# Carrying the first two chunks' loads and one-hot blocks across iterations of the ten-step L1 loop

A Trainium2 kernel in raw Bass, reviewed for correctness before it was run.

## The reference

~~~python
import numpy as np
import jax
import jax.numpy as jnp
def _softmax(x, axis=-1):
    return jax.nn.softmax(x, axis=axis)
def _gelu(x):
    return jax.nn.gelu(x, approximate=True)
def _silu(x):
    return jax.nn.silu(x)
def _sigmoid(x):
    return jax.nn.sigmoid(x)
def _layernorm(x, axis=-1, eps=1e-05):
    m = jnp.mean(x, axis=axis, keepdims=True)
    v = jnp.var(x, axis=axis, keepdims=True)
    return (x - m) / jnp.sqrt(v + eps)
def _scatter_add(tgt, idx, src, axis=0):
    return tgt.at[idx].add(src)
def _segment_sum(src, seg, n):
    return jax.ops.segment_sum(src, seg, n)
kernel_name = 'mk_gnn_resnorm_d4_gnn_r32_98088c'
def setup_inputs(seed: int=0):
    np.random.seed(seed)
    _w = jnp.asarray
    def _rec_inputs():
        import jax
        import jax.numpy as jnp
        _gk = jax.random.key(seed)
        x = -0.0005121 + 1.001 * jax.random.normal(jax.random.fold_in(_gk, 1), (3125, 32), jnp.float32)
        src = jax.random.randint(jax.random.fold_in(_gk, 2), (100000,), 0, 3125, jnp.int32)
        dst = jax.random.randint(jax.random.fold_in(_gk, 3), (100000,), 0, 3125, jnp.int32)
        _o = jnp.argsort(dst, stable=True)
        src = src[_o]
        dst = dst[_o]
        edge_attr_4 = 0.000398945 + 1.00003 * jax.random.normal(jax.random.fold_in(_gk, 12), (100000, 4), jnp.float32)
        edge_weight = jax.random.uniform(jax.random.fold_in(_gk, 14), (100000,), jnp.float32, 0.0, 1)
        return (x, src, dst, edge_attr_4, edge_weight)
    x, src, dst, edge_attr_4, edge_weight = _rec_inputs()
    def _L0_gnn_setup():
        import jax, jax.numpy as jnp
        import numpy as np
        N_NODES = 3125
        N_EDGES = 50000
        D_FEAT = 32
        key = jax.random.key(seed)
        k1, k2, k3 = jax.random.split(key, 3)
        features = jax.random.normal(k1, (N_NODES, D_FEAT), dtype=jnp.float32)
        src = jax.random.randint(k2, (N_EDGES,), 0, N_NODES, dtype=jnp.int64)
        dst = jax.random.randint(k3, (N_EDGES,), 0, N_NODES, dtype=jnp.int64)
        return {'features': features, 'src': src, 'dst': dst}
    _L0_gnn_all = _L0_gnn_setup()
    _L0_gnn_in = {k: v for k, v in _L0_gnn_all.items() if k in ()}
    del _L0_gnn_all
    def _L1_gnn_setup():
        import jax, jax.numpy as jnp
        import numpy as np
        N_NODES = 3125
        N_EDGES = 50000
        C = 32
        key = jax.random.key(seed)
        k1, k2, k3, k4 = jax.random.split(key, 4)
        signal = jax.random.normal(k1, (N_NODES, C), dtype=jnp.float32)
        weights = jax.random.uniform(k2, (N_EDGES,), dtype=jnp.float32)
        edge_src = jax.random.randint(k3, (N_EDGES,), 0, N_NODES)
        edge_dst = jax.random.randint(k4, (N_EDGES,), 0, N_NODES)
        return {'signal': signal, 'weights': weights, 'edge_src': edge_src, 'edge_dst': edge_dst, 'itr': 10}
    _L1_gnn_all = _L1_gnn_setup()
    _L1_gnn_in = {k: v for k, v in _L1_gnn_all.items() if k in ()}
    del _L1_gnn_all
    def _L2_gnn_setup():
        import jax, jax.numpy as jnp
        import numpy as np
        N = 3125
        E = 50000
        D = 32
        L = 3
        def _gcn_norm(edge_index, edge_weight, n):
            loop = jnp.arange(n)
            src = jnp.concatenate([edge_index[0], loop])
            dst = jnp.concatenate([edge_index[1], loop])
            w = jnp.concatenate([edge_weight, jnp.ones((n,), edge_weight.dtype)])
            deg = jax.ops.segment_sum(w, dst, num_segments=n)
            dinv = jnp.where(deg > 0, jax.lax.rsqrt(deg), jnp.zeros_like(deg))
            return (src, dst, dinv[src] * w * dinv[dst])
        key = jax.random.key(seed)
        ks = jax.random.split(key, 6)
        X = jax.random.normal(ks[0], (N, D), jnp.float32)
        edge_index = jax.random.randint(ks[1], (2, E), 0, N)
        edge_weight = jax.random.uniform(ks[2], (E,), jnp.float32)
        conv_w = jax.random.normal(ks[3], (L, 8, D, D), jnp.float32) * np.float32(1.0 / np.sqrt(D))
        conv_b = jnp.zeros((L, 8, D), jnp.float32)
        wc = jax.random.normal(ks[4], (L, 3, D), jnp.float32) * np.float32(0.1)
        bg = jnp.zeros((L, 4, D), jnp.float32)
        return dict(X=X, edge_index=edge_index, edge_weight=edge_weight, conv_w=conv_w, conv_b=conv_b, wc=wc, bg=bg)
    _L2_gnn_all = _L2_gnn_setup()
    _L2_gnn_in = {k: v for k, v in _L2_gnn_all.items() if k in ('conv_w', 'conv_b', 'wc', 'bg')}
    del _L2_gnn_all
    def _L3_gnn_setup():
        import jax, jax.numpy as jnp
        import numpy as np
        N_NODES = 3125
        N_EDGES = 50000
        IN_DIM = 32
        HID = 64
        OUT_DIM = 32
        EDGE_DIM = 4
        key = jax.random.key(seed)
        ks = jax.random.split(key, 12)
        x = jax.random.normal(ks[0], (N_NODES, IN_DIM), dtype=jnp.float32)
        edge_index = jax.random.randint(ks[1], (2, N_EDGES), 0, N_NODES, dtype=jnp.int32)
        edge_attr = jax.random.normal(ks[2], (N_EDGES, EDGE_DIM), dtype=jnp.float32)
        def lin(k, fan_in, fan_out):
            kw, kb = jax.random.split(k)
            bound = 1.0 / np.sqrt(fan_in)
            W = jax.random.uniform(kw, (fan_in, fan_out), minval=-bound, maxval=bound, dtype=jnp.float32)
            b = jax.random.uniform(kb, (fan_out,), minval=-bound, maxval=bound, dtype=jnp.float32)
            return (W, b)
        W1, b1 = lin(ks[3], 2 * IN_DIM, HID)
        W2, b2 = lin(ks[4], HID, 2 * HID)
        W3, b3 = lin(ks[5], 2 * HID, HID)
        W4, b4 = lin(ks[6], HID, OUT_DIM)
        return {'x': x, 'edge_index': edge_index, 'edge_attr': edge_attr, 'W1': W1, 'b1': b1, 'W2': W2, 'b2': b2, 'W3': W3, 'b3': b3, 'W4': W4, 'b4': b4}
    _L3_gnn_all = _L3_gnn_setup()
    _L3_gnn_in = {k: v for k, v in _L3_gnn_all.items() if k in ('W1', 'b1', 'W2', 'b2', 'W3', 'b3', 'W4', 'b4')}
    del _L3_gnn_all
    return {'x': x, 'src': src, 'dst': dst, 'edge_attr_4': edge_attr_4, 'edge_weight': edge_weight, 'L2_gnn_conv_w': _L2_gnn_in['conv_w'], 'L2_gnn_conv_b': _L2_gnn_in['conv_b'], 'L2_gnn_wc': _L2_gnn_in['wc'], 'L2_gnn_bg': _L2_gnn_in['bg'], 'L3_gnn_W1': _L3_gnn_in['W1'], 'L3_gnn_b1': _L3_gnn_in['b1'], 'L3_gnn_W2': _L3_gnn_in['W2'], 'L3_gnn_b2': _L3_gnn_in['b2'], 'L3_gnn_W3': _L3_gnn_in['W3'], 'L3_gnn_b3': _L3_gnn_in['b3'], 'L3_gnn_W4': _L3_gnn_in['W4'], 'L3_gnn_b4': _L3_gnn_in['b4']}
def reference(x, src, dst, edge_attr_4, edge_weight, L2_gnn_conv_w, L2_gnn_conv_b, L2_gnn_wc, L2_gnn_bg, L3_gnn_W1, L3_gnn_b1, L3_gnn_W2, L3_gnn_b2, L3_gnn_W3, L3_gnn_b3, L3_gnn_W4, L3_gnn_b4):
    import jax
    import jax.numpy as jnp
    def _L0_gnn_ref(features, src, dst):
        import jax, jax.numpy as jnp
        import numpy as np
        N_NODES = 3125
        N_EDGES = 50000
        D_FEAT = 32
        messages = features[src]
        h = jax.ops.segment_sum(messages, dst, num_segments=N_NODES)
        return h
    def _L1_gnn_ref(signal, weights, edge_src, edge_dst, itr):
        import jax, jax.numpy as jnp
        import numpy as np
        N_NODES = 3125
        N_EDGES = 50000
        C = 32
        n = signal.shape[0]
        sqrt_w = jnp.sqrt(weights)[:, None]
        def step(f, _):
            up = jnp.maximum(f[edge_dst] - f[edge_src], 0.0) * sqrt_w
            inf_norm = jax.ops.segment_max(up, edge_src, num_segments=n)
            inf_norm = jnp.maximum(inf_norm, 0.0)
            return (f + inf_norm, None)
        out, _ = jax.lax.scan(step, signal, None, length=itr)
        return out
    def _L2_gnn_ref(X, edge_index, edge_weight, conv_w, conv_b, wc, bg):
        import jax, jax.numpy as jnp
        import numpy as np
        N = 3125
        E = 50000
        D = 32
        L = 3
        def _gcn_norm(edge_index, edge_weight, n):
            loop = jnp.arange(n)
            src = jnp.concatenate([edge_index[0], loop])
            dst = jnp.concatenate([edge_index[1], loop])
            w = jnp.concatenate([edge_weight, jnp.ones((n,), edge_weight.dtype)])
            deg = jax.ops.segment_sum(w, dst, num_segments=n)
            dinv = jnp.where(deg > 0, jax.lax.rsqrt(deg), jnp.zeros_like(deg))
            return (src, dst, dinv[src] * w * dinv[dst])
        n = X.shape[0]
        src, dst, nw = _gcn_norm(edge_index, edge_weight, n)
        def gcn(x, W, b):
            xw = x @ W
            agg = jax.ops.segment_sum(nw[:, None] * xw[src], dst, num_segments=n)
            return agg + b
        out = X
        for l in range(conv_w.shape[0]):
            x = out
            H = jnp.zeros((n, conv_w.shape[-1]), x.dtype)
            C = jnp.zeros_like(H)
            Wl, bl = (conv_w[l], conv_b[l])
            I = jax.nn.sigmoid(gcn(x, Wl[0], bl[0]) + gcn(H, Wl[1], bl[1]) + wc[l, 0] * C + bg[l, 0])
            F = jax.nn.sigmoid(gcn(x, Wl[2], bl[2]) + gcn(H, Wl[3], bl[3]) + wc[l, 1] * C + bg[l, 1])
            T = jnp.tanh(gcn(x, Wl[4], bl[4]) + gcn(H, Wl[5], bl[5]) + bg[l, 2])
            C = F * C + I * T
            O = jax.nn.sigmoid(gcn(x, Wl[6], bl[6]) + gcn(H, Wl[7], bl[7]) + wc[l, 2] * C + bg[l, 3])
            out = O * jnp.tanh(C)
        return out
    def _L3_gnn_ref(x, edge_index, edge_attr, W1, b1, W2, b2, W3, b3, W4, b4):
        import jax, jax.numpy as jnp
        import numpy as np
        N_NODES = 3125
        N_EDGES = 50000
        IN_DIM = 32
        HID = 64
        OUT_DIM = 32
        EDGE_DIM = 4
        j_idx = edge_index[0]
        i_idx = edge_index[1]
        x_j = x[j_idx]
        x_i = x[i_idx]
        msg = jnp.concatenate([x_i, x_j - x_i], axis=-1)
        h = jax.nn.relu(msg @ W1 + b1)
        h = jax.nn.relu(h @ W2 + b2)
        h = jax.nn.relu(h @ W3 + b3)
        m = h @ W4 + b4
        s = jax.ops.segment_sum(m, i_idx, num_segments=N_NODES)
        cnt = jax.ops.segment_sum(jnp.ones((m.shape[0],), m.dtype), i_idx, num_segments=N_NODES)
        return s / jnp.maximum(cnt, 1.0)[:, None]
    edge_index = jnp.stack([src, dst])
    x = _layernorm(x + _L0_gnn_ref(x, src, dst), axis=-1)
    x = _layernorm(x + _L1_gnn_ref(x, edge_weight, src, dst, 10), axis=-1)
    x = _layernorm(x + _L2_gnn_ref(x, edge_index, edge_weight, L2_gnn_conv_w, L2_gnn_conv_b, L2_gnn_wc, L2_gnn_bg), axis=-1)
    x = _layernorm(x + _L3_gnn_ref(x, edge_index, edge_attr_4, L3_gnn_W1, L3_gnn_b1, L3_gnn_W2, L3_gnn_b2, L3_gnn_W3, L3_gnn_b3, L3_gnn_W4, L3_gnn_b4), axis=-1)
    return x
_drawn_inputs = setup_inputs
def setup_inputs(seed=0):
    import zlib
    import numpy as np
    out = dict(_drawn_inputs(seed))
    spreads = {'L2_gnn_conv_b': (0.0, 0.1), 'L2_gnn_bg': (0.0, 0.416)}
    factors = {'edge_weight': 8.0,
     'L2_gnn_conv_w': 5.475,
     'L2_gnn_wc': 8.0,
     'L3_gnn_W1': 2.986,
     'L3_gnn_b1': 8.0,
     'L3_gnn_b2': 5.636,
     'L3_gnn_b3': 2.822}
    for name, (base, spread) in spreads.items():
        noise = np.random.default_rng([zlib.crc32(name.encode()), seed]).standard_normal(out[name].shape)
        drawn = base * np.exp(spread * noise) if base else spread * noise
        out[name] = jnp.asarray(drawn.astype(out[name].dtype))
    for name, factor in factors.items():
        out[name] = (out[name] * factor).astype(out[name].dtype)
    return out
~~~

## The kernel before

This version passed the check below.

Parts that the change does not touch are left out, as marked.

~~~python
from contextlib import ExitStack, contextmanager
import concourse.bass as bass
from concourse import mybir
F32, I32, U32, BF16 = mybir.dt.float32, mybir.dt.int32, mybir.dt.uint32, mybir.dt.bfloat16
I16, U8 = mybir.dt.int16, mybir.dt.uint8
ALU, ACT, AX = mybir.AluOpType, mybir.ActivationFunctionType, mybir.AxisListType
N, E, D = 3125, 100000, 32
P = 128
HI = -(-N // P)
NPAD = HI * P
RUN = -(-(N + E) // P)
DMA_TILES, HOT_TILES = 21, 16
CT = DMA_TILES + HOT_TILES
SETS = (DMA_TILES, DMA_TILES, DMA_TILES - HOT_TILES)
CHUNKS = -(-(RUN + 1) // CT)
COLS = CHUNKS * CT
HOT = HOT_TILES * P
BANK = 512
HOT_BANKS = HOT // BANK
RING, ACT_RING = 8, 3
ACT_BLOCKS = (8, 16, 24)
DVE_BLOCKS = tuple(b for b in range(HI) if b not in ACT_BLOCKS)
SPLIT = 3 * D
EP, EF = 125, 800
SORT = 1024
LOG_F, LOG_N = 10, 17
ID_BITS = 17
ID_MASK = (1 << ID_BITS) - 1
KEY_BIAS = 64
EPS = 1e-5
HID = 64
assert ACT_BLOCKS[-1] == HI - 1 and CHUNKS % 2 == 0
assert EP * EF == E and HOT_TILES * D == BANK and HOT == HOT_BANKS * BANK
DST_BLOCKS = 5
DST_GROUPS = HI // DST_BLOCKS
DST_NODES = DST_BLOCKS * P
BUCKETS = DST_GROUPS * HI
FILLS = BUCKETS + 3 * DST_GROUPS
TILE, QUADS, STEPS1 = BANK, 4, 58
SUBS = TILE // P
TILES = QUADS * STEPS1
SLOTS = TILES * TILE
PER = SLOTS // P
CHUNK = QUADS * TILE
FILLER = BUCKETS * P + KEY_BIAS
TABLE_BLOCKS = HI
INFO = 8
# ... lines 48 to 52 left out
BUCKET_ORDER = sorted(range(BUCKETS), key=expected_step)
LAST_TILES = RUN + 1 - (CHUNKS - 1) * CT
LAST_BANKS = 2
LAST_HOT_END = DMA_TILES + LAST_BANKS * BANK // P
def banks_of(sets, k):
    return LAST_BANKS if k == len(sets) * CHUNKS - 1 else HOT_BANKS
ONE_SHARE, TWO_SHARES, MLP_SHARE = (SETS[1], CT), (SETS[2], CT), (SETS[1], SETS[1] + BANK // P)
# ... lines 60 to 64 left out
def program(nc, x, src, dst, edge_weight, conv_w, conv_b, wc, bg, W1, b1, W2, b2, W3, b3, W4, b4, out):
    ctx = ExitStack()
    keys_dram = nc.dram_tensor("keys_dram", [2, P, SORT], I32, kind="Internal").ap()
    sorted_dram = nc.dram_tensor("sorted_dram", [2, P * SORT], I32, kind="Internal").ap()
    slot_dst_dram = nc.dram_tensor("slot_dst_dram", [SLOTS], I16, kind="Internal").ap()
    slot_src_dram = nc.dram_tensor("slot_src_dram", [SLOTS], I16, kind="Internal").ap()
    slot_weight_dram = nc.dram_tensor("slot_weight_dram", [SLOTS], F32, kind="Internal").ap()
    slot_inside_dram = nc.dram_tensor("slot_inside_dram", [SLOTS], U8, kind="Internal").ap()
    source_dram = nc.dram_tensor("source_dram", [STEPS1, P, CHUNK], BF16, kind="Internal").ap()
    best_dram = nc.dram_tensor("best_dram", [SLOTS + 1, D], F32, kind="Internal").ap()
    def quads_of(rows, k):
        return rows.rearrange("(q k s) -> k q s", q=QUADS, k=STEPS1)[k]
    edges_dram = [nc.dram_tensor(f"edges_dram{o}", [E + 1, 2], I32, kind="Internal").ap() for o in range(2)]
    table_dram = nc.dram_tensor("table_dram", [NPAD, D], F32, kind="Internal").ap()
    scan_dram = nc.dram_tensor("scan_dram", [P * COLS, D], F32, kind="Internal").ap()
    scan_rows = scan_dram.rearrange("(p t) c -> p t c", p=P)
    hot_index_dram = nc.dram_tensor("hot_index_dram", [len(SETS), CHUNKS * HOT_TILES, P], I16, kind="Internal").ap()
    table_nodes = table_dram.rearrange("(h p) c -> p h c", p=P)
    @contextmanager
    def phase(*names):
        with ExitStack() as own:
            sems = [own.enter_context(nc.semaphore(n)) for n in names]
# ... lines 87 to 90 left out
            for num, after in zip(nums, nums[1:] + [None]):
                if after != num + 1:
                    nc.gpsimd.dma_reset(range(first, num + 1))
                    nc.all_engine_barrier(sems_to_clear=range(first, num + 1))
                    first = after
    def chain(engine, sem):
        count = [0]
        def link(instruction):
            count[0] += 1
            instruction.then_inc(sem, 1)
            engine.wait_ge(sem, count[0])
        return link
    with ctx:
        def sb(name, shape, dt=F32, stack=ctx):
            return stack.enter_context(nc.sbuf_tensor(name, shape, dt))
# ... lines 106 to 132 left out
        def split_rows(link, of, cols=slice(0, HI)):
            left, of = spare[:, cols, :], of[:, cols, :]
            V = nc.vector
# ... lines 136 to 212 left out
        HOTS = CHUNKS * HOT_TILES
        HOT_PARTS = [(b, min(P, HOTS - b * P)) for b in range(-(-HOTS // P))]
# ... lines 215 to 218 left out
        def read_records(dve, link, o, sets, got, tmp, tmp2, hot_cols, hot_rows, hot_t, cols_ready, cols_turned, index_ready):
            V = nc.vector
# ... lines 221 to 234 left out
            V.drain().then_inc(index_ready, 1)
        def turn_hot_index(pe, count, hot_cols, hot_t, cols_ready, cols_turned):
            pe.wait_ge(cols_ready, 1)
            for i in range(count):
# ... lines 239 to 247 left out
        with ExitStack() as own:
# ... lines 249 to 251 left out
            turned = own.enter_context(nc.psum_tensor("turned", [P, SORT], F32))
# ... lines 253 to 381 left out
            EB = 20
# ... lines 383 to 402 left out
            hist = own.enter_context(nc.psum_tensor("hist", [P, BANK], F32))
            sums = own.enter_context(nc.psum_tensor("sums", [P, BANK], F32))
            full_t = own.enter_context(nc.psum_tensor("full_t", [P, BANK], F32))
            hot_t = [own.enter_context(nc.psum_tensor(f"hot_t{i}", [P, BANK], F32)) for i in range(2)]
            with phase("sort_in", "turn_ready", "turned_done", "copied", "keys_out", "keys_in0", "keys_in1", "ends_loaded", "const_done", "vec",
# ... lines 408 to 419 left out
                def _(sp):
# ... lines 421 to 434 left out
                    sp.dma_start(before_key[1:P, :], sorted_dram[0, PER - 1:SLOTS - 1].rearrange("(p t) -> p t", p=P - 1)).then_inc(keys_in0, 16)
                    sp.dma_start(sub_key[:, :].unsqueeze(2), sorted_dram[0:1, 0:SLOTS].rearrange("o (j s) -> o j s", s=P)[:, :, 0:1], allow_slow_non_contiguous=True).then_inc(keys_in0, 16)
                    for q in range(QUADS - 1):
                        at = (q + 1) * STEPS1 * TILE - 1
                        sp.dma_start(cross_key[:, q:q + 1], sorted_dram[0, at:at + 1].partition_broadcast(P)).then_inc(keys_in0, 16)
                    sp.wait_ge(slots_ready, 1)
                    sp.dma_start(slot_src_dram.rearrange("(p t) -> p t", p=P), slot_src[:, :]).then_inc(slots_out, 16)
                    sp.dma_start(slot_inside_dram.rearrange("(p t) -> p t", p=P), slot_inside[:, :]).then_inc(slots_out, 16)
                    sp.wait_ge(slots_out, 32)
                    store_hot_index(sp, (1, 2), hot_rows, index_ready, index_out)
# ... lines 445 to 495 left out
                def _(dve):
                    link = chain(dve, vec)
                    V = nc.vector
# ... lines 499 to 724 left out
        BY_SRC, BY_DST = 0, 1
        LAST = RUN - (CHUNKS - 1) * CT
# ... lines 727 to 730 left out
        def layer_norm(dve, link, norm_ready, norm_root, count, to, of):
            V = nc.vector
# ... lines 733 to 739 left out
            V.drain().then_inc(norm_ready, 1)
            dve.wait_ge(norm_root, count)
            link(V.reciprocal(stat[:, 3, :], stat[:, 2, :]))
            link(V.tensor_tensor(to, to, stat[:, 3, :].unsqueeze(2).broadcast_to([P, HI, D]), ALU.mult))
        def root(act, norm_ready, norm_root, count):
            act.wait_ge(norm_ready, count)
            act.activation(stat[:, 2, :], stat[:, 1, :], ACT.Sqrt).then_inc(norm_root, 1)
        def gather_chunk(pool, o, k, chunk_in, used, share):
# ... lines 748 to 755 left out
        def gather_chunks(pool, o, chunk_in, used, share):
            for k in range(CHUNKS):
                gather_chunk(pool, o, k, chunk_in, used, share)
            for i in range(2):
                pool.wait_ge(chunk_in[i], dmas_until(CHUNKS - 2 + i, share))
        def hot_blocks(dve, sets, k, part, index_rows, hot, hot_index_in, hot_ready, hot_used):
            if index_count(sets, k):
                dve.wait_ge(hot_index_in[k % 2], index_count(sets, k))
            w = banks_of(sets, k) * BANK
            for i in part:
# ... lines 766 to 768 left out
                nc.vector.tensor_scalar(hot[n % RING][:, 0:w], index_rows[k % 2][:, 0:w], node_f[:, DVE_BLOCKS[i]:DVE_BLOCKS[i] + 1],
                                        None, ALU.is_equal).then_inc(hot_ready, 1)
        def act_hot_block(act, sets, n, index_rows, far, act_hot, hot_index_in, far_ready, act_hot_ready, act_hot_used, acc_done):
            k, i = divmod(n, len(ACT_BLOCKS))
# ... lines 773 to 800 left out
        def load_first_index(sp, s, index_rows, hot_index_in, hot_ready, act_hot_ready):
            sp.wait_ge(hot_ready, CHUNKS * len(DVE_BLOCKS))
            sp.wait_ge(act_hot_ready, CHUNKS * len(ACT_BLOCKS))
            sp.dma_start(index_rows[0][:, :], hot_index_of(s, 0)).then_inc(hot_index_in[0], 16)
        def multiply_hot(pe, sets, hot, act_hot, acc, moved, summed, hot_ready, hot_used, act_hot_ready, act_hot_used, acc_done, acc_moved, sum_done, row_ready):
            def sum_up(k):
                for j in range(banks_of(sets, k)):
# ... lines 808 to 886 left out
        def join_runs(dve, link, o, op, turned, last_turned, joined_ready):
            V = nc.vector
# ... lines 889 to 892 left out
        def fix_ends(dve, link, op, turned, last_turned, fix_in, fix_ready):
# ... lines 894 to 896 left out
            nc.vector.drain().then_inc(fix_ready, 1)
        def gather_ends(pool, o, table, stored, count, fix_in, fix_ready, ends_in_):
            for s in stored:
                pool.wait_ge(s, count)
            row = bass.IndirectOffsetOnAxis(ap=fix_row[o][:, :], axis=0)
            pool.indirect_dma_start(fix[:, :], None, table, row).then_inc(fix_in, 16)
# ... lines 903 to 909 left out
            for sem in ends_in_:
                pool.wait_ge(sem, 16 * per)
        def carry(link, k, tile, before):
            if k:
# ... lines 914 to 916 left out
        def spread_own_rows(link, k, o, value):
            V = nc.vector
# ... lines 919 to 938 left out
        COMMON = ("chunk_in0", "chunk_in1", "used", "vec", "result_ready", "staged_ready", "stored0", "stored1",
                  "last_ready", "last_turned", "joined_ready", "fix_in", "fix_ready", "ends_in",
                  "rows_ready", "table_in", "norm_ready", "norm_root")
        HOTS_ = ("hot_index_in0", "hot_index_in1", "hot_ready", "hot_used", "far_ready", "act_hot_ready", "act_hot_used",
                 "acc_done", "acc_moved", "sum_done", "row_ready")
        FIRST_PART, SECOND_PART = range(0, 16), range(16, len(DVE_BLOCKS))
        def sum_chunk(dve, link, k, factor, chunk_in, row_ready, used, share=ONE_SHARE, shares=1):
            V = nc.vector
# ... lines 947 to 950 left out
        with ExitStack() as hots:
            chunk_buffers(hots, 1)
            hot_buffers(hots, 1)
            with ExitStack() as own:
                acc = [own.enter_context(nc.psum_tensor(f"acc0_{i}", [P, BANK], F32)) for i in range(7)]
                summed = own.enter_context(nc.psum_tensor("summed0", [P, BANK], F32))
                with phase(*COMMON, *HOTS_, "got_done") as (
# ... lines 958 to 961 left out
                    SHARES = (2, 1)
                    RECORDS = -(-PER // CHUNKS)
# ... lines 964 to 992 left out
                    def _(dve):
                        link = chain(dve, vec)
                        for m in range(len(SHARES) * CHUNKS + 1):
# ... lines 996 to 1001 left out
                            if m < len(SHARES) * CHUNKS:
                                hot_blocks(dve, SHARES, m, SECOND_PART, index_rows, hot, hot_index_in, hot_ready, hot_used)
                            if whole_chunk:
                                scan_value(dve, link, c, BY_DST, ALU.add, staged_ready, result_ready)
# ... lines 1006 to 1013 left out
        with ExitStack() as own:
            index_rows = [sb(f"dst_rows{i}", [P, QUADS, TILE], I16, own) for i in range(2)]
            source = [sb(f"source{i}", [P, CHUNK], BF16, own) for i in range(3)]
            factor = [sb(f"factor{i}", [P, TILE], F32, own) for i in range(3)]
            joined = [sb(f"joined{i}", [P, TILE], U8, own) for i in range(3)]
            hot = [[sb(f"dst_hot{i}_{b}", [P, CHUNK], BF16, own) for b in range(DST_BLOCKS)] for i in range(2)]
            moved = [sb(f"parts_out{i}", [SPLIT, 2 * TILE], BF16, own) for i in range(2 * QUADS)]
            risen = sb("risen", [P, TILE], F32, own)
            best = [sb(f"best{i}", [P, TILE], F32, own) for i in range(2)]
            best_out = [sb(f"best_out{i}", [P, TILE], F32, own) for i in range(3)]
            group_best = sb("group_best", [P, DST_GROUPS, HI, D], F32, own)
            cross_best = sb("cross_best", [P, HI, D], F32, own)
            pick = sb("pick", [P, QUADS - 1, P], F32, own)
            acc = [own.enter_context(nc.psum_tensor(f"acc1_{i}", [P, 2 * TILE], F32)) for i in range(3)]
            rise = [own.enter_context(nc.psum_tensor(f"rise{i}", [P, TILE], F32)) for i in range(2)]
            with ExitStack() as early:
# ... lines 1030 to 1032 left out
                with phase("vec", "root_ready", "root_done", "slots_ready", "slots_out", "src_in0", "src_in1", "made", "made_out0", "made_out1", "made_out2") as (
# ... lines 1034 to 1036 left out
                    def _(pool):
                        pool.iota(pick[:, 0, :], [[0, P]], base=0, channel_multiplier=1,
                                  allow_small_or_imprecise_dtypes=True).then_inc(root_ready, 1)
                    @block.sync
                    def _(sp):
                        for k in range(STEPS1 + 2):
                            if k < STEPS1:
                                if k >= 2:
                                    sp.wait_ge(made, k - 1)
                                sp.dma_start(index_rows[k % 2][:, :, :], quads_of(slot_src_dram, k).partition_broadcast(P)).then_inc(src_in[k % 2], 16)
                            if k >= 2:
                                c = k - 2
                                sp.wait_ge(made, c + 1)
                                sp.dma_start(source_dram[c], source[c % 3][:, :]).then_inc(made_out[c % 3], 16)
                        sp.wait_ge(slots_ready, 2)
                        sp.dma_start(slot_dst_dram.rearrange("(p t) -> p t", p=P), slot_dst[:, :]).then_inc(slots_out, 16)
                        sp.dma_start(slot_weight_dram.rearrange("(p t) -> p t", p=P), slot_weight[:, :]).then_inc(slots_out, 16)
                        sp.wait_ge(slots_out, 32)
                        for i in range(3):
                            sp.wait_ge(made_out[i], 16 * len(range(i, STEPS1, 3)))
                    @block.scalar
                    def _(act):
# ... lines 1059 to 1061 left out
                    def _(dve):
                        link = chain(dve, vec)
                        V = nc.vector
# ... lines 1065 to 1074 left out
                        for q in range(QUADS - 1, -1, -1):
                            if q < QUADS - 1:
                                at = float(q * D + D - 1)
                                link(V.tensor_scalar(pick[:, q, :], pick[:, 0, :], at, None, ALU.is_equal))
                        for k in range(STEPS1):
                            dve.wait_ge(src_in[k % 2], 16 * (k // 2 + 1))
                            if k >= 3:
                                dve.wait_ge(made_out[k % 3], 16 * (k // 3))
                            V.tensor_scalar(source[k % 3][:, :], index_rows[k % 2][:, :, :].rearrange("p q s -> p (q s)"), node_f[:, 0:1],
                                            None, ALU.is_equal).then_inc(made, 1)
            GROUPS = 5
            GROUP = HI // GROUPS
            with nc.Fori(0, 10):
                with phase("vec", "index_in0", "index_in1", "source_in0", "source_in1", "source_in2", "factor_in0", "factor_in1", "factor_in2",
                           "hot_ready", "tile_done", "tile_moved", "chunk_done", "sum_done", "risen_ready", "best_ready", "turned_ready",
                           "stored0", "stored1", "stored2", "landed", "complete", "picked", "ends_in") as (
                        block, vec, index_in0, index_in1, source_in0, source_in1, source_in2, factor_in0, factor_in1, factor_in2,
                        hot_ready, tile_done, tile_moved, chunk_done, sum_done, risen_ready, best_ready, turned_ready,
                        stored0, stored1, stored2, landed, complete, picked, ends_in):
                    index_in, source_in = (index_in0, index_in1), (source_in0, source_in1, source_in2)
                    factor_in, stored = (factor_in0, factor_in1, factor_in2), (stored0, stored1, stored2)
                    LAST1 = STEPS1 - 1
                    @block.sync
                    def _(sp):
                        def load_index(k):
                            sp.dma_start(index_rows[k % 2][:, :, :], quads_of(slot_dst_dram, k).partition_broadcast(P)).then_inc(index_in[k % 2], 16)
                        def load_source(k):
                            sp.dma_start(source[k % 3][:, :], source_dram[k]).then_inc(source_in[k % 3], 16)
                        def load_factor(k):
                            sp.dma_start(factor[k % 3][:, :], quads_of(slot_weight_dram, k).unsqueeze(1).broadcast_to([QUADS, D, TILE])).then_inc(factor_in[k % 3], 16)
                            sp.dma_start(joined[k % 3][:, :], quads_of(slot_inside_dram, k).unsqueeze(1).broadcast_to([QUADS, D, TILE])).then_inc(factor_in[k % 3], 16)
                        def pass_landed(c):
                            sp.wait_ge(stored[c % 3], 16 * (c // 3 + 1))
                            sp.sem_inc(landed, 1)
                        for k in range(2):
                            load_index(k)
                            load_source(k)
                            load_factor(k)
                        for k in range(STEPS1 + 2):
                            if k + 2 < STEPS1:
                                sp.wait_ge(hot_ready, (k + 1) * DST_BLOCKS)
                                load_index(k + 2)
                                if k:
                                    sp.wait_ge(chunk_done, k)
                                load_source(k + 2)
                            if 2 <= k + 1 < STEPS1:
                                if k >= 2:
                                    sp.wait_ge(best_ready, k - 1)
                                load_factor(k + 1)
                            if k >= 2:
                                c = k - 2
                                sp.wait_ge(turned_ready, c + 1)
                                if c:
                                    pass_landed(c - 1)
                                sp.dma_start(best_dram[c * CHUNK:(c + 1) * CHUNK, :].rearrange("(p s) c -> p (s c)", p=P),
                                             best_out[c % 3][:, :]).then_inc(stored[c % 3], 16)
                        pass_landed(LAST1)
                    @block.gpsimd
                    def _(pool):
                        for i in BUCKET_ORDER:
                            steps_of = pool.value_load(bucket_steps[0:1, i:i + 1], min_val=1, max_val=STEPS1)
                            pool.wait_ge(landed, steps_of)
                            pool.sem_inc(complete, 1)
                            g, h = divmod(i, HI)
                            pool.indirect_dma_start(group_best[:, g, h, :], None, best_dram,
                                                    bass.IndirectOffsetOnAxis(ap=best_row[:, i:i + 1], axis=0)).then_inc(ends_in, 16)
                        pool.wait_ge(ends_in, 16 * BUCKETS)
                    @block.tensor
                    def _(pe):
                        table = parts[:, :, :, :].rearrange("p b s c -> p (b s c)")
                        def find_blocks(n):
                            k, q = divmod(n, QUADS)
                            spots = [pe.alloc_register(f"spot{n}_{j}") for j in range(1 + SUBS)]
                            pe.load(spots, tile_info[0:1, q * STEPS1 + k, 0:1 + SUBS])
                            at = [pe.snap(r, donate=True, min_val=0, max_val=(HI - (1 if j else DST_BLOCKS)) * P) for j, r in enumerate(spots)]
                            blocks = ([table[:, b * P:][:, bass.ds(at[0], P)] for b in range(DST_BLOCKS)]
                                      + [table[:, bass.ds(a, P)] for a in at[1:]])
                            for block in blocks:
                                pe.lower_ap(block, for_matmul_weights=True)
                            return blocks
                        def gather(k, q, blocks):
                            n = k * QUADS + q
                            if n >= 3:
                                pe.wait_ge(tile_moved, n - 2)
                            for b in range(DST_BLOCKS):
                                if not q:
                                    pe.wait_ge(hot_ready, k * DST_BLOCKS + b + 1)
                                nc.tensor.matmul(acc[n % 3][:, 0:TILE], blocks[b],
                                                 hot[k % 2][b][:, q * TILE:(q + 1) * TILE], start=(b == 0), stop=(b == DST_BLOCKS - 1))
                            ahead = find_blocks(n + 1) if n + 1 < TILES else None
                            if not q:
                                pe.wait_ge(source_in[k % 3], 16 * (k // 3 + 1))
                            for j in range(SUBS):
                                at = q * TILE + j * P
                                last = nc.tensor.matmul(acc[n % 3][:, TILE + j * P:TILE + (j + 1) * P],
                                                        blocks[DST_BLOCKS + j],
                                                        source[k % 3][:, at:at + P], start=True, stop=True)
                            last.then_inc(tile_done, 1)
                            return ahead
                        def sum_up(k):
                            if k >= 2:
                                pe.wait_ge(risen_ready, k - 1)
                            for sign, of in enumerate((sum_parts, minus_parts)):
                                for q in range(QUADS):
                                    n = k * QUADS + q
                                    pe.wait_ge(tile_moved, n + 1)
                                    last = nc.tensor.matmul(rise[k % 2][q * D:(q + 1) * D, :], of[:, :], moved[n % (2 * QUADS)][:, sign * TILE:(sign + 1) * TILE],
                                                            start=(sign == 0), stop=(sign == 1))
                            last.then_inc(sum_done, 1)
                        blocks = find_blocks(0)
                        for k in range(STEPS1):
                            for q in range(QUADS):
                                blocks = gather(k, q, blocks)
                                if q == 1 and k:
                                    sum_up(k - 1)
                            nc.tensor.drain().then_inc(chunk_done, 1)
                        sum_up(LAST1)
                        pe.wait_ge(turned_ready, STEPS1)
                        for q in range(QUADS - 1):
                            last = nc.tensor.matmul(rise[STEPS1 % 2][:, q * D:(q + 1) * D], pick[:, q, :], best_out[LAST1 % 3][:, TILE - D:TILE], start=True, stop=True)
                        last.then_inc(picked, 1)
                    @block.scalar
                    def _(act):
                        for n in range(TILES):
                            act.wait_ge(tile_done, n + 1)
                            if n >= 2 * QUADS:
                                act.wait_ge(sum_done, n // QUADS - 1)
                            act.activation(moved[n % (2 * QUADS)][:, :], acc[n % 3][0:SPLIT, :], ACT.Copy).then_inc(tile_moved, 1)
                    @block.vector
                    def _(dve):
                        link = chain(dve, vec)
                        V = nc.vector
                        def hot_block(k, b):
                            if k >= STEPS1:
                                return
                            if not b:
                                dve.wait_ge(index_in[k % 2], 16 * (k // 2 + 1))
                                if k >= 2:
                                    dve.wait_ge(chunk_done, k - 1)
                            V.tensor_scalar(hot[k % 2][b][:, :], index_rows[k % 2][:, :, :].rearrange("p q s -> p (q s)"), node_f[:, b:b + 1],
                                            None, ALU.is_equal).then_inc(hot_ready, 1)
                        def rise_by_weight(c):
                            if c < 0:
                                return
                            dve.wait_ge(sum_done, c + 1)
                            dve.wait_ge(factor_in[c % 3], 32 * (c // 3 + 1))
                            V.scalar_tensor_tensor(risen[:, :], rise[c % 2][:, :], 0.0, factor[c % 3][:, :], ALU.max, ALU.mult).then_inc(risen_ready, 1)
                        def scan_best(c):
                            if c < 0:
                                return
                            dve.wait_ge(risen_ready, c + 1)
                            V.tensor_tensor_scan(best[c % 2][:, :], joined[c % 3][:, :], risen[:, :], best[(c - 1) % 2][:, TILE - 1:TILE] if c else 0.0,
                                                 ALU.mult, ALU.max).then_inc(best_ready, 1)
                        def turn_best(c):
                            if c < 0:
                                return
                            if c >= 3:
                                dve.wait_ge(stored[c % 3], 16 * (c // 3))
                            dve.wait_ge(best_ready, c + 1)
                            V.transpose(best_out[c % 3][:, :], best[c % 2][:, :]).then_inc(turned_ready, 1)
                        for k in range(STEPS1 + 2):
                            for b in range(3):
                                hot_block(k, b)
# ... lines 1238 to 1240 left out
                            hot_block(k, 4)
                            turn_best(k - 2)
                        dve.wait_ge(picked, 1)
                        for q in range(QUADS - 1):
                            to = spare if q else cross_best
                            link(V.tensor_tensor(to[:, :, :], crossing[:, q, :].unsqueeze(2).broadcast_to([P, HI, D]),
                                                 rise[STEPS1 % 2][:, q * D:(q + 1) * D].unsqueeze(1).broadcast_to([P, HI, D]), ALU.mult))
                            if q:
                                link(V.tensor_tensor(cross_best[:, :, :], cross_best[:, :, :], spare[:, :, :], ALU.max))
                        dve.wait_ge(ends_in, 16 * BUCKETS)
                        for g in range(DST_GROUPS):
                            link(V.tensor_tensor(cross_best[:, :, :], cross_best[:, :, :], group_best[:, g, :, :], ALU.max))
                        link(V.tensor_tensor(rows[:, :, :], rows[:, :, :], cross_best[:, :, :], ALU.add))
                        split_rows(link, rows)
        with ExitStack() as hots:
            chunk_buffers(hots, 2)
            hot_buffers(hots, 2)
            with phase("vec", "norm_ready", "norm_root", "rows_ready", "table_in", "index_in") as (
                    block, vec, norm_ready, norm_root, rows_ready, table_in, index_in):
                @block.scalar
                def _(act):
                    root(act, norm_ready, norm_root, 1)
                @block.sync
                def _(sp):
                    sp.dma_start(index_rows[0][:, :], hot_index_of(1, 0)).then_inc(index_in, 16)
                    sp.wait_ge(index_in, 16)
                    sp.wait_ge(rows_ready, 1)
                    sp.dma_start(table_nodes, rows[:, :, :]).then_inc(table_in, 16)
                    sp.wait_ge(table_in, 16)
                @block.vector
                def _(dve):
                    link = chain(dve, vec)
                    V = nc.vector
                    link(V.tensor_tensor(ends[:, :, :], state[:, :, :], rows[:, :, :], ALU.add))
                    layer_norm(dve, link, norm_ready, norm_root, 1, state[:, :, :], ends[:, :, :])
                    link(V.tensor_tensor(rows[:, :, :], state[:, :, :], inv_root[:, :].unsqueeze(2).broadcast_to([P, HI, D]), ALU.mult))
                    V.drain().then_inc(rows_ready, 1)
                    split_rows(link, rows[:, :, :])
            GATES = (0, 4, 6)
            GW = len(GATES) * D
            with ExitStack() as own:
# ... lines 1282 to 1287 left out
                psum = [own.enter_context(nc.psum_tensor(f"bank{i}", [P, BANK], F32)) for i in range(8)]
                acc, summed = psum[0:7], psum[7]
                with nc.Fori(0, 3) as layer:
                    with phase(*COMMON, *HOTS_, "weights_in", "bias_ready", "agg_ready", "agg_turned", "flat_ready", "gates_done", "act_done",
                               "out_ready", "out_done", "ends_in1", "ends_in2", "ends_in3", "ends_in4") as (
                            block, chunk_in0, chunk_in1, used, vec, result_ready, staged_ready, stored0, stored1,
                            last_ready, last_turned, joined_ready, fix_in, fix_ready, ends_in_, rows_ready, table_in, norm_ready, norm_root,
# ... lines 1295 to 1300 left out
                        def columns(g):
                            return slice(g * GROUP, (g + 1) * GROUP)
                        def of_gate(i, g):
                            return psum[g][:, 0:GROUP * GW].rearrange("p (h n) -> p h n", n=GW)[:, :, i * D:(i + 1) * D]
                        @block.sync
                        def _(sp):
                            for i, g in enumerate(GATES):
# ... lines 1308 to 1310 left out
                                sp.dma_start(bias_in[D:D + 1, 2, i * D:(i + 1) * D], bg[bass.ds(layer, 1), (0, 2, 3)[i], :]).then_inc(weights_in, 16)
                            sp.dma_start(peep[:, :], wc[bass.ds(layer, 1), 2, :].broadcast_to([P, D])).then_inc(weights_in, 16)
                            for k in range(CHUNKS + 2):
                                if k < CHUNKS:
# ... lines 1315 to 1329 left out
                        def _(pe):
                            multiply_hot(pe, (1,), hot, act_hot, acc, moved, summed, hot_ready, hot_used, act_hot_ready, act_hot_used, acc_done, acc_moved, sum_done, row_ready)
                            turn_last(pe, acc[0], last_ready, last_turned, joined_ready)
                            for g in range(GROUPS):
# ... lines 1334 to 1368 left out
                        def _(dve):
                            link = chain(dve, vec)
                            V = nc.vector
# ... lines 1372 to 1427 left out
        PAIRS = -(-CT // 2)
        STEP = BANK // P
        STEPS = [(i, min(STEP, PAIRS - i)) for i in range(0, PAIRS, STEP)]
        NS = len(STEPS)
        with ExitStack() as own:
# ... lines 1433 to 1450 left out
            acc = own.enter_context(nc.psum_tensor("acc3", [P, BANK], F32))
            ps0 = own.enter_context(nc.psum_tensor("ps0", [P, BANK], F32))
            ps1 = own.enter_context(nc.psum_tensor("ps1", [P, BANK], F32))
            ps2 = [own.enter_context(nc.psum_tensor(f"ps2_{i}", [P, BANK], F32)) for i in range(2)]
            ps3 = own.enter_context(nc.psum_tensor("ps3", [P, BANK], F32))
            ps4 = [own.enter_context(nc.psum_tensor(f"ps4_{i}", [P, BANK // D, D], F32)) for i in range(2)]
            with phase(*COMMON, "hot_index_in0", "hot_index_in1", "hot_ready", "acc_done", "acc_moved",
# ... lines 1458 to 1464 left out
                LOADS = 2 * 5 + 2
                AHEAD_OF = 3
                TOTAL = CHUNKS * NS
# ... lines 1468 to 1470 left out
                def _(sp):
# ... lines 1472 to 1480 left out
                    sp.dma_start(bias2[:, :], col(b2)).then_inc(weights_in, 16)
                    sp.dma_start(bias4[:, :], b4.partition_broadcast(P)).then_inc(table_in, 16)
                    for k in range(CHUNKS + 3):
                        if k < CHUNKS:
# ... lines 1485 to 1487 left out
                            of = hot_index_dram[1, first:first + BANK // P, :].rearrange("i p -> (i p)")
                            sp.dma_start(index_rows[k % 2][:, :], of.partition_broadcast(P)).then_inc(hot_index_in[k % 2], 16)
                        if k >= 3:
                            store_chunk(sp, k - 3, staged_ready, stored)
# ... lines 1492 to 1623 left out
                def _(dve):
                    link = chain(dve, vec)
                    V = nc.vector
# ... lines 1627 to 1632 left out
                    def hot_columns(k):
# ... lines 1634 to 1636 left out
                        for b in range(HI):
                            V.tensor_scalar(hot[b][:, :], index_rows[k % 2][:, :], node_f[:, b:b + 1], None, ALU.is_equal).then_inc(hot_ready, 1)
                    def make_messages(k):
                        wait_rows(dve, k, chunk_in, MLP_SHARE, row_ready)
# ... lines 1641 to 1684 left out
_INS = ["x", "src", "dst", "edge_weight", "L2_gnn_conv_w", "L2_gnn_conv_b", "L2_gnn_wc", "L2_gnn_bg",
        "L3_gnn_W1", "L3_gnn_b1", "L3_gnn_W2", "L3_gnn_b2", "L3_gnn_W3", "L3_gnn_b3", "L3_gnn_W4", "L3_gnn_b4"]
def kernel(**inputs):
# ... lines 1688 to 1692 left out
    for name in _INS:
        a = _np.ascontiguousarray(inputs[name])
        arrays[f"in_{name}"] = a
        args.append(nc.dram_tensor(f"in_{name}", a.shape, mybir.dt.from_np(a.dtype), kind="ExternalInput").ap())
    args.append(nc.dram_tensor("out_rows", (N, D), F32, kind="ExternalOutput").ap())
# ... lines 1698 to 1701 left out
~~~

## The change

Each of the ten L1 iterations used to open by loading the index rows, source blocks, factors and joined flags of chunks 0 and 1 and building their one-hot blocks, while the tensor engine waited. These inputs do not change between iterations. The change therefore loads them once in a small phase before the loop, and has each iteration reload them at its tail, under the end-of-iteration gather and max work. Semaphore thresholds inside the loop are shifted to count only chunks 2 to 57 plus the tail prefetch.

~~~diff
--- before.py
+++ after.py
@@ -1083,8 +1083,38 @@
                             V.tensor_scalar(source[k % 3][:, :], index_rows[k % 2][:, :, :].rearrange("p q s -> p (q s)"), node_f[:, 0:1],
                                             None, ALU.is_equal).then_inc(made, 1)
             GROUPS = 5
             GROUP = HI // GROUPS
+            AHEAD = 2
+            def load_index(sp, k, index_in):
+                sp.dma_start(index_rows[k % 2][:, :, :], quads_of(slot_dst_dram, k).partition_broadcast(P)).then_inc(index_in[k % 2], 16)
+            def load_source(sp, k, source_in):
+                sp.dma_start(source[k % 3][:, :], source_dram[k]).then_inc(source_in[k % 3], 16)
+            def load_factor(sp, k, factor_in):
+                sp.dma_start(factor[k % 3][:, :], quads_of(slot_weight_dram, k).unsqueeze(1).broadcast_to([QUADS, D, TILE])).then_inc(factor_in[k % 3], 16)
+                sp.dma_start(joined[k % 3][:, :], quads_of(slot_inside_dram, k).unsqueeze(1).broadcast_to([QUADS, D, TILE])).then_inc(factor_in[k % 3], 16)
+            def make_hot(k, b, hot_ready):
+                nc.vector.tensor_scalar(hot[k % 2][b][:, :], index_rows[k % 2][:, :, :].rearrange("p q s -> p (q s)"), node_f[:, b:b + 1],
+                                        None, ALU.is_equal).then_inc(hot_ready, 1)
+            def loads_before(k):
+                return k // 3 + (0 if k % 3 < AHEAD else 1)
+            with phase("index_in0", "index_in1", "source_in0", "source_in1", "factor_in0", "factor_in1", "hot_ready") as (
+                    block, index_in0, index_in1, source_in0, source_in1, factor_in0, factor_in1, hot_ready):
+                @block.sync
+                def _(sp):
+                    for k in range(AHEAD):
+                        load_index(sp, k, (index_in0, index_in1))
+                    for k in range(AHEAD):
+                        load_source(sp, k, (source_in0, source_in1))
+                        load_factor(sp, k, (factor_in0, factor_in1))
+                    for sem, count in ((index_in0, 16), (index_in1, 16), (source_in0, 16), (source_in1, 16), (factor_in0, 32), (factor_in1, 32)):
+                        sp.wait_ge(sem, count)
+                @block.vector
+                def _(dve):
+                    for k in range(AHEAD):
+                        dve.wait_ge((index_in0, index_in1)[k], 16)
+                        for b in range(DST_BLOCKS):
+                            make_hot(k, b, hot_ready)
             with nc.Fori(0, 10):
                 with phase("vec", "index_in0", "index_in1", "source_in0", "source_in1", "source_in2", "factor_in0", "factor_in1", "factor_in2",
                            "hot_ready", "tile_done", "tile_moved", "chunk_done", "sum_done", "risen_ready", "best_ready", "turned_ready",
                            "stored0", "stored1", "stored2", "landed", "complete", "picked", "ends_in") as (
@@ -1095,41 +1125,43 @@
                     factor_in, stored = (factor_in0, factor_in1, factor_in2), (stored0, stored1, stored2)
                     LAST1 = STEPS1 - 1
                     @block.sync
                     def _(sp):
-                        def load_index(k):
-                            sp.dma_start(index_rows[k % 2][:, :, :], quads_of(slot_dst_dram, k).partition_broadcast(P)).then_inc(index_in[k % 2], 16)
-                        def load_source(k):
-                            sp.dma_start(source[k % 3][:, :], source_dram[k]).then_inc(source_in[k % 3], 16)
-                        def load_factor(k):
-                            sp.dma_start(factor[k % 3][:, :], quads_of(slot_weight_dram, k).unsqueeze(1).broadcast_to([QUADS, D, TILE])).then_inc(factor_in[k % 3], 16)
-                            sp.dma_start(joined[k % 3][:, :], quads_of(slot_inside_dram, k).unsqueeze(1).broadcast_to([QUADS, D, TILE])).then_inc(factor_in[k % 3], 16)
                         def pass_landed(c):
                             sp.wait_ge(stored[c % 3], 16 * (c // 3 + 1))
                             sp.sem_inc(landed, 1)
-                        for k in range(2):
-                            load_index(k)
-                            load_source(k)
-                            load_factor(k)
                         for k in range(STEPS1 + 2):
                             if k + 2 < STEPS1:
-                                sp.wait_ge(hot_ready, (k + 1) * DST_BLOCKS)
-                                load_index(k + 2)
+                                if k >= AHEAD:
+                                    sp.wait_ge(hot_ready, (k + 1 - AHEAD) * DST_BLOCKS)
+                                load_index(sp, k + 2, index_in)
                                 if k:
                                     sp.wait_ge(chunk_done, k)
-                                load_source(k + 2)
+                                load_source(sp, k + 2, source_in)
                             if 2 <= k + 1 < STEPS1:
                                 if k >= 2:
                                     sp.wait_ge(best_ready, k - 1)
-                                load_factor(k + 1)
+                                load_factor(sp, k + 1, factor_in)
                             if k >= 2:
                                 c = k - 2
                                 sp.wait_ge(turned_ready, c + 1)
                                 if c:
                                     pass_landed(c - 1)
                                 sp.dma_start(best_dram[c * CHUNK:(c + 1) * CHUNK, :].rearrange("(p s) c -> p (s c)", p=P),
                                              best_out[c % 3][:, :]).then_inc(stored[c % 3], 16)
+                        sp.wait_ge(hot_ready, (STEPS1 - AHEAD) * DST_BLOCKS)
+                        for k in range(AHEAD):
+                            load_index(sp, k, index_in)
                         pass_landed(LAST1)
+                        sp.wait_ge(chunk_done, STEPS1)
+                        sp.wait_ge(best_ready, STEPS1)
+                        for k in range(AHEAD):
+                            load_source(sp, k, source_in)
+                            load_factor(sp, k, factor_in)
+                        for i in range(AHEAD):
+                            sp.wait_ge(index_in[i], 16 * (STEPS1 // 2))
+                            sp.wait_ge(source_in[i], 16 * len(range(i, STEPS1, 3)))
+                            sp.wait_ge(factor_in[i], 32 * len(range(i, STEPS1, 3)))
                     @block.gpsimd
                     def _(pool):
                         for i in BUCKET_ORDER:
                             steps_of = pool.value_load(bucket_steps[0:1, i:i + 1], min_val=1, max_val=STEPS1)
@@ -1156,15 +1188,15 @@
                             n = k * QUADS + q
                             if n >= 3:
                                 pe.wait_ge(tile_moved, n - 2)
                             for b in range(DST_BLOCKS):
-                                if not q:
-                                    pe.wait_ge(hot_ready, k * DST_BLOCKS + b + 1)
+                                if not q and k >= AHEAD:
+                                    pe.wait_ge(hot_ready, (k - AHEAD) * DST_BLOCKS + b + 1)
                                 nc.tensor.matmul(acc[n % 3][:, 0:TILE], blocks[b],
                                                  hot[k % 2][b][:, q * TILE:(q + 1) * TILE], start=(b == 0), stop=(b == DST_BLOCKS - 1))
                             ahead = find_blocks(n + 1) if n + 1 < TILES else None
-                            if not q:
-                                pe.wait_ge(source_in[k % 3], 16 * (k // 3 + 1))
+                            if not q and k >= AHEAD:
+                                pe.wait_ge(source_in[k % 3], 16 * loads_before(k))
                             for j in range(SUBS):
                                 at = q * TILE + j * P
                                 last = nc.tensor.matmul(acc[n % 3][:, TILE + j * P:TILE + (j + 1) * P],
                                                         blocks[DST_BLOCKS + j],
@@ -1204,21 +1236,20 @@
                     def _(dve):
                         link = chain(dve, vec)
                         V = nc.vector
                         def hot_block(k, b):
-                            if k >= STEPS1:
+                            if not AHEAD <= k < STEPS1:
                                 return
                             if not b:
-                                dve.wait_ge(index_in[k % 2], 16 * (k // 2 + 1))
-                                if k >= 2:
-                                    dve.wait_ge(chunk_done, k - 1)
-                            V.tensor_scalar(hot[k % 2][b][:, :], index_rows[k % 2][:, :, :].rearrange("p q s -> p (q s)"), node_f[:, b:b + 1],
-                                            None, ALU.is_equal).then_inc(hot_ready, 1)
+                                dve.wait_ge(index_in[k % 2], 16 * (k // 2))
+                                dve.wait_ge(chunk_done, k - 1)
+                            make_hot(k, b, hot_ready)
                         def rise_by_weight(c):
                             if c < 0:
                                 return
                             dve.wait_ge(sum_done, c + 1)
-                            dve.wait_ge(factor_in[c % 3], 32 * (c // 3 + 1))
+                            if c >= AHEAD:
+                                dve.wait_ge(factor_in[c % 3], 32 * loads_before(c))
                             V.scalar_tensor_tensor(risen[:, :], rise[c % 2][:, :], 0.0, factor[c % 3][:, :], ALU.max, ALU.mult).then_inc(risen_ready, 1)
                         def scan_best(c):
                             if c < 0:
                                 return
@@ -1246,8 +1277,13 @@
                             link(V.tensor_tensor(to[:, :, :], crossing[:, q, :].unsqueeze(2).broadcast_to([P, HI, D]),
                                                  rise[STEPS1 % 2][:, q * D:(q + 1) * D].unsqueeze(1).broadcast_to([P, HI, D]), ALU.mult))
                             if q:
                                 link(V.tensor_tensor(cross_best[:, :, :], cross_best[:, :, :], spare[:, :, :], ALU.max))
+                        for k in range(AHEAD):
+                            dve.wait_ge(index_in[k], 16 * (STEPS1 // 2))
+                            dve.wait_ge(chunk_done, STEPS1 - AHEAD + k + 1)
+                            for b in range(DST_BLOCKS):
+                                make_hot(k, b, hot_ready)
                         dve.wait_ge(ends_in, 16 * BUCKETS)
                         for g in range(DST_GROUPS):
                             link(V.tensor_tensor(cross_best[:, :, :], cross_best[:, :, :], group_best[:, g, :, :], ALU.max))
                         link(V.tensor_tensor(rows[:, :, :], rows[:, :, :], cross_best[:, :, :], ALU.add))
~~~

## The check

The check is the build for the chip, then a run in the instruction-level simulator with its race detector on. The run must end, and the outputs must be finite and agree with the reference within bounds. The ways it can end:

A. it passes
B. a data race: two accesses to the same memory (SBUF, PSUM or DRAM) that nothing orders, a PSUM bank conflict among them
C. a semaphore race: a wait that different increments can meet, or an increment or clear that is not ordered with a wait and can change what the wait sees
D. deadlock or hang: instructions wait on each other for ever, whether the build finds the cycle, the simulator stops, or the run times out
E. NaN or inf turns up in an output or on the way
F. wrong values: finite, but they differ from the reference by more than the check allows
G. a read of memory that was never written or still holds another tile's data, or an access out of bounds
H. the build refuses the kernel: no space, an operand or instruction that the hardware rules do not allow, or a check of the builder such as low-precision accumulation
I. the chip stops the program with an error

## The review, before the run

Constants: `STEPS1 = 58`, `AHEAD = 2`, `DST_BLOCKS = 5`. Semaphores restart at zero in each phase.

**Semaphore counts per iteration**
- `index_in0` receives chunks 2, 4, …, 56 (28 loads) and then chunk 0, so 29. `index_in1` also gets 29. The tail waits for `16 * (STEPS1 // 2)` = 464, which matches. `hot_block(k)` waits `16 * (k // 2)`, so chunk 2 waits for 16, its first load here.
- `source_in0` receives 3, 6, …, 57 (19) plus chunk 0, so 20. `source_in1` gets 18 + 1 = 19, and `source_in2` gets 19. `len(range(i, 58, 3))` gives 20 and 19 for i = 0 and 1. `loads_before` gives 1 for k = 2, 1 for k = 3, 19 for 56 and 19 for 57, all correct.
- `factor_in` has the same pattern at 32 per chunk, since `load_factor(k + 1)` covers 2 to 57.
- `hot_ready` reaches 56·5 = 280, then 290 after the tail. PE's `(k - AHEAD) * DST_BLOCKS + b + 1` is exact. SP's `(k + 1 - AHEAD) * DST_BLOCKS` is 5(k−1), so chunk k is made before `index_rows[k % 2]` is overwritten.

**Buffer reuse at the tail**
- `index_rows`: SP waits for `hot_ready` 280, after the last in-loop reads (chunks 56 and 57). Safe.
- `hot[0]` and `hot[1]`: DVE waits for `chunk_done` 57 and 58. These come from a PE drain after the matmuls of chunks 56 and 57. Safe.
- `source[0]` and `source[1]`: SP waits for `chunk_done` 58. Safe.
- `factor` and `joined`: SP waits for `best_ready` 58. The scan follows `risen_ready`, so both operands have been read. Safe.
- Every earlier load on a reused DMA semaphore was waited for by its consumer before the tail load is issued. No wait can be met by the wrong transfer.

**Start of an iteration**
- SP's early `load_index(2)` overwrites `index_rows[0]`, whose reader ran in the previous phase or iteration. `load_source(2)` and `load_factor(2)` go to slot 2, last used by chunk 56.
- PE reads chunks 0 and 1 of `hot` and `source` with no wait, and DVE reads their factors with none. SP waits for all prefetch DMAs before leaving either phase, so those bytes have landed.

**Least trusted place**
The ten `make_hot` writes in the opening phase have no consumer waiting on `hot_ready`. The last ten increments in each iteration have none either. Their ordering rests on the phase exit and `all_engine_barrier(sems_to_clear=...)`.

The Trainium skill's PSUM page says an increment on a drain marks completion where a trailing nop does not, so this barrier has to drain each engine. The old kernel already depended on that exit. `chunk_done` 57 and 58 had no waiter. DVE's last `vec` chain could run after Pool finished, yet Pool issued `dma_reset` over that range. In the loop, chained DVE work also follows the tail writes on the same queue.

**Deadlock**
SP issues tail index loads after `turned_ready` 58 and `hot_ready` 280, neither of which needs tail work. DVE waits for `picked`, then the index loads. It waits for `ends_in` afterwards, and Pool's gathers need only `pass_landed(LAST1)`. That call sits before SP's `chunk_done` and `best_ready` waits, which are already reachable. No cycle.

**Inputs and values**
The early phase waits for `slots_out` and `made_out`, so `slot_dst_dram`, `slot_weight_dram` and `source_dram` are complete. `slot_inside_dram` was stored and waited for earlier. All are loop-invariant, and nothing shown between tail and next trip touches the prefetched buffers. The tenth trip's prefetch is unused but waited for.

**Build**
There are no new buffers or operand forms. The helpers now sit in `program`'s scope. A clash such as an omitted helper also called `load_index` cannot be excluded from the excerpt, but nothing shown calls one.

Chances: A 86%, B 4%, C 3%, D 2%, E 0.5%, F 1%, G 0.5%, H 2.5%, I 0.5%.

Forecast: A

## The result

The version passed the check. It also gave the right result on a Trainium2 chip.

## Which parts matter

Each of these was run through the same check:

- the change without its part at lines 1165 to 1215 (from `if not q:`) of the kernel before: failed with a data race ("RaceCondition: Single-core race (core 0) / WRITE(dst_hot0_0) without proper synchronization with prior op READ(dst_hot0_0) which is PE instruction #6884, but this WRITE is only synchronized with PE instructions through #6883. / Prior Instruction I-23622 :  PE Matmult out=[dt.float32@acc1_0_set:[[1024, 128], [1, 512]]] in=[dt.bfloat16@dst_hot0_0_set:[[2048, 128], [1, 512]], dt.bfloat16@parts_set:R[PE_tmp_23580][[3200, 128], [1, 128]]] start_tensor_calc=True stop_tensor_calc=False tile_size=(128, 128) tile_position=(0, 0) ")

## Why

The change holds because every chunk number shift is matched on all engines, and because each tail prefetch waits for the last reader of its buffer.

**Counts inside a trip.** Chunks 0 and 1 no longer add anything before chunk 2. DVE's first in-loop `hot_ready` increments are therefore 1 to 5, for chunk 2. PE asks for exactly those with `pe.wait_ge(hot_ready, (k - AHEAD) * DST_BLOCKS + b + 1)`. Each in-trip index load is counted by `dve.wait_ge(index_in[k % 2], 16 * (k // 2))`, which is 16 for chunk 2. `loads_before` gives 1 for chunks 2 and 3 and 19 for chunks 56 and 57, matching the loads issued by then.

Had PE kept the old threshold under the new `k >= AHEAD` guard (not run), chunk 2 would wait for 11. PE's wait in `gather(2, 0)` comes before the drain that raises `chunk_done` to 3. DVE's eleventh increment comes from `hot_block(4, 0)`, which waits for `chunk_done` 3. PE and DVE would wait on each other.

**Hot blocks.** PE reads chunks 0 and 1 with no `hot_ready` wait in the trip, so DVE must not write them early in the trip. `if not AHEAD <= k < STEPS1:` sees to that. The run without the part from line 1165 to 1215 restores the old `hot_block` and the old `source_in` wait, and it fails with a data race on `dst_hot0_0`.

The reported read can be placed. By the counts, PE in that run cannot pass its wait for `source_in0` 16 in chunk 0, tile 0. The first such increment in the phase belongs to chunk 3's load, which SP issues only after `chunk_done` 1. PE raises that later in code order, so it gets no further than the five hot matmuls of the first tile. The reported matmul has `start_tensor_calc=True`, so it is block 0 of that tile in the first trip. DVE's rewrite for chunk 2 needs `chunk_done` 1 as well. The conflicting write is therefore `hot_block(0, 0)`, which waits only for an index load. By count that load is chunk 2's, so the values would also be wrong. The hang and the wrong values come from the counts; the tool reported only the race.

**Tail reuse.**
- `hot[0]` and `hot[1]` are rewritten after `chunk_done` 57 and 58 (`STEPS1 - AHEAD + k + 1`), which PE raises on drains. DVE has also passed `dve.wait_ge(picked, 1)` before these writes, and PE issues the `picked` matmul after both drains, so the two waits name an order that the code already holds.
- `index_rows` is reloaded after `hot_ready` 280, the count once chunks 56 and 57 are made.
- `source` waits for `chunk_done` 58; `factor` and `joined` wait for `best_ready` 58.
- SP ends with waits for every prefetch: 464 on each `index_in`, 320 and 304 on `source_in`, 640 and 608 on `factor_in`. Without those on `source_in` and `factor_in` the next trip's unguarded reads could meet loads in flight (not run); the tail `index_in` loads are also waited for by DVE.

**Not settled.** The passing run shows that the phase exit orders the unawaited `make_hot` writes before the next trip's reads. It does not show which instruction in that exit does so. The left-out part undoes two edits at once, so they are not tested apart. No run removes a single tail wait, and no timing is shown.

## On a chip

The version also gave the right result on a Trainium2 chip; that is one result, and it does not settle whether other timings could differ there. The DMA page of the Trainium skill warns that transfers in flight on one semaphore can meet a wait early; the code closes this by waiting for the earlier load before reusing its semaphore, and by waiting for the full 32 on each `factor_in` pair.

## The review in hindsight

The review was right. The step that decided it was recounting each semaphore over a whole trip from the shifted start: 28 + 1 loads on `index_in0`, 20 and 19 on `source_in`, and 280 then 290 on `hot_ready`. It then matched each tail write to its last reader.

It put least trust in the `make_hot` writes that nobody waits for and argued from the phase barrier, which the pass bears out. Its supporting remark that in the loop chained DVE work follows the tail writes on the same queue is true, but as worded it reaches only the loop; the opening phase has no such work. The skill's VectorE page also reports stale data when one DVE op reads what the op just before it wrote with no semaphore between, so queue order is not a completion signal. The barrier is the argument that covers both phases.

It noted that PE reads chunks 0 and 1 "with no wait", and closed this by the DMAs having landed and by the barrier. The other half is that `hot_block` skips those chunks in the trip, which its count of 56·5 on `hot_ready` implies but which it did not name. The run with that part undone shows this half is just as necessary.

## What to carry to other kernels

When loads or built blocks move from the head of a loop to its tail, recount every threshold on every engine, because semaphores restarted per trip now begin at a later item. Where a consumer drops its wait for an item, check that the producer no longer writes that item before the read in the same trip, that later writes to the buffer wait for the read, and that the write made before the trip is ordered ahead of it; undoing the producer's half here, together with a `source_in` wait, gave a data race. For each tail write, name the last reader of the buffer and the wait that covers it, and check that the trip's exit waits for every prefetch.
